# A change to a kernel

A Trainium2 kernel in raw Bass for eight cores. Each change is traced through the code before it is run; then its result is given, and at the end why.

## The kernel

This version passes the check below. Parts that the changes do not touch are left out, as marked.

~~~python
from contextlib import ExitStack
import concourse.bass as bass
from concourse import mybir
F32 = mybir.dt.float32
F32R = mybir.dt.float32r
ALU = mybir.AluOpType
ACT = mybir.ActivationFunctionType
AX = mybir.AxisListType
def vit_tower(
    nc: bass.Bass,
    xT_in: bass.AP,
    WT_in: bass.AP,
    pos_in: bass.AP,
    tok_in: bass.AP,
    Wqk_in: bass.AP,
    Wv_in: bass.AP,
    W_proj: bass.AP,
    b_proj: bass.AP,
    phiT_in: bass.AP,
    gT_in: bass.AP,
    bT_in: bass.AP,
    w1_in: bass.AP,
# ... lines 23 to 26 left out
):
    B, _, KC, TOK = xT_in.shape
    EMB = WT_in.shape[2]
    TT = TOK // 2
    TE = TT + TT % 2
    HEADS = 12
    HS = EMB // HEADS
    HG = 4
    GROUPS = HEADS // HG
    FC = 96
    NX = 2 * w1_in.shape[0]
    SJ = phiT_in.shape[2]
    SLOTS = 128 * SJ
    NPX = SLOTS // NX
    HID = w1_in.shape[3]
    HC = HID // 128
    CAUS = 3 * TT
    LOADED = pos_in.shape[0]
    SCALE = float(HS) ** -0.5
    FAR = 1.0e30
    EPS = 1e-5
    EPS_NORM = 1e-6
    PAIRS = NX // 2
    NW1, NW2 = 6, 5
    REST = EMB - 128
    YW = EMB + 1
    GE = NX // SJ
    assert TOK == 2 * TT and REST == 64 and GE % 2 == 0 and EMB == 2 * FC
    assert GE * NPX == 128 and B * NPX == 128 and B == 8
    ctx = ExitStack()
    with ctx:
        def sb(name, shape, dtype=F32):
            return ctx.enter_context(nc.sbuf_tensor(name, shape, dtype))
        def sbp(phase, name, shape, dtype=F32):
            return phase.enter_context(nc.sbuf_tensor(name, shape, dtype))
        def sem(name):
            return ctx.enter_context(nc.semaphore(name))
        def wait_past(eng, signal, value):
            if value > 0:
                eng.wait_ge(signal, value)
        ctx.enter_context(nc.allow_non_contiguous_dma(reason="rows of a token's features or of a patch"))
        ct_d = nc.dram_tensor("combine_scratch", (B, 128, SJ * TOK), F32, kind="Internal").ap()
        ps = ctx.enter_context(nc.psum_tensor("ps", [128, 8, 512], F32))
# ... lines 70 to 76 left out
        ew1 = [sb("ew1_0", [128, 3, HID])]
        early = [sb(f"early{u}", [128, max(KC * TOK, 3 * HID, 2 * HC * EMB)]) for u in range(3)]
        h2_all = sb("h2_all", [TT, B, 2, EMB])
        ein = [sb(f"ein{j}", [128, GE * YW]) for j in range(SJ)]
# ... lines 81 to 88 left out
        phase_a = ExitStack()
        ctx.enter_context(phase_a)
        mask = sbp(phase_a, "mask", [TT, CAUS])
        WT = early[0][:, 0:KC * EMB].rearrange("p (k e) -> p k e", k=KC)
        wqk = sbp(phase_a, "wqk", [LOADED, 2, GROUPS, 128])
        wv = sbp(phase_a, "wv", [LOADED, 2, EMB])
        wproj = sbp(phase_a, "wproj", [128, GROUPS, EMB])
        phiT = sbp(phase_a, "phiT", [FC, 2, SJ, 128])
        bproj = sbp(phase_a, "bproj", [LOADED, EMB])
# ... lines 98 to 107 left out
        st1 = sbp(phase_a, "st1", [TT, 2, 6])
        mv1 = sbp(phase_a, "mv1", [TT, 2, 2])
        ve1 = sbp(phase_a, "ve1", [TT, 2])
        rs1 = sbp(phase_a, "rs1", [TT, 2])
        xn1 = sbp(phase_a, "xn1", [LOADED, 2, EMB])
        xn1T = sbp(phase_a, "xn1T", [FC + 1, 2, TOK])
        qk_twice = sbp(phase_a, "qk_twice", [128, 2, GROUPS, TOK])
        q_high = sbp(phase_a, "q_high", [128, GROUPS, TOK], F32R)
        qT = sbp(phase_a, "qT", [128, GROUPS, TOK], F32R)
        k_high = sbp(phase_a, "k_high", [128, GROUPS, HG, TOK], F32R)
        k_rest = sbp(phase_a, "k_rest", [128, GROUPS, HG, TOK], F32R)
        vaug = sbp(phase_a, "vaug", [TT, 2, HEADS, 2 * HS])
        S = sbp(phase_a, "S", [TT, HEADS, CAUS])
        mn = sbp(phase_a, "mn", [TT, 2, HEADS])
        PT = sbp(phase_a, "PT", [TT, 3, HEADS, TT])
        den = sbp(phase_a, "den", [128, GROUPS, TOK])
        onT = sbp(phase_a, "onT", [128, GROUPS, TOK])
        st2 = sbp(phase_a, "st2", [TT, 2, 6])
        mv2 = sbp(phase_a, "mv2", [TT, 2, 2])
        ve2 = sbp(phase_a, "ve2", [TT, 2])
        rs2 = sbp(phase_a, "rs2", [TT, 2])
        xn2_all = sbp(phase_a, "xn2", [TT, 4, EMB + 1])
        def LT(i):
            return LT_all[i % 2]
        def Td(i):
            return Td_all[i % 2]
        def xn2(i):
            return xn2_all[:, 2 * (i % 2):2 * (i % 2) + 2, :]
        xn2T = sbp(phase_a, "xn2T", [FC, 2, TOK])
        slot_max = sbp(phase_a, "slot_max", [128, SJ])
        E = sbp(phase_a, "E", [TT, 2, SLOTS])
        rz = sbp(phase_a, "rz", [128, SJ])
        w1_loaded = [sem(f"w1_loaded{u}") for u in range(NW1)]
        w2_loaded = [sem(f"w2_loaded{u}") for u in range(NW2)]
        x_loaded = [sem(f"x_loaded{u}") for u in range(2)]
        WT_loaded = sem("WT_loaded")
        pos_loaded = sem("pos_loaded")
        wqk_loaded = sem("wqk_loaded")
        wv_loaded = sem("wv_loaded")
        phi_loaded = sem("phi_loaded")
        wproj_loaded = sem("wproj_loaded")
        cols_loaded = sem("cols_loaded")
        bproj_loaded = sem("bproj_loaded")
        pool_set = sem("pool_set")
        ident_set = sem("ident_set")
        mask_set = sem("mask_set")
        keys_cleared = sem("keys_cleared")
        dve_set = sem("dve_set")
        parity_ready = sem("parity_ready")
        rest_sign_ready = sem("rest_sign_ready")
        posb_ready = sem("posb_ready")
        phisq_ready = sem("phisq_ready")
        phisum_ready = sem("phisum_ready")
        phieps_ready = sem("phieps_ready")
        phirs_ready = sem("phirs_ready")
        phin_ready = sem("phin_ready")
        phisq = E[0:FC, :, :].rearrange("p c (j q) -> p c j q", j=SJ)
        posadd = xn1[:, :, :]
        def load_x(eng, i):
            eng.dma_start(xT[i % 2], xT_in[i]).then_inc(x_loaded[i % 2], 16)
        def load_w1(eng, p):
            eng.dma_start(ew1[p % NW1][:, :, :], w1_in[p]).then_inc(w1_loaded[p % NW1], 16)
        def load_w2(eng, p):
            eng.dma_start(ew2[p % NW2][:, :, :, :], w2_in[p]).then_inc(w2_loaded[p % NW2], 16)
        def setup_sp(sp):
            load_x(sp, 0)
            sp.dma_start(posb[:, :, :], pos_in).then_inc(pos_loaded, 16)
            sp.dma_start(wqk[:, :, :, :], Wqk_in).then_inc(wqk_loaded, 16)
            sp.dma_start(phiT[:, :, :, :], phiT_in).then_inc(phi_loaded, 16)
            load_x(sp, 1)
            sp.dma_start(wproj[:, :, :], W_proj).then_inc(wproj_loaded, 16)
        def setup_act(act):
            act.dma_start(WT[:, :, :], WT_in).then_inc(WT_loaded, 16)
            act.dma_start(posadd, tok_in).then_inc(pos_loaded, 16)
            act.dma_start(wv[:, :, :], Wv_in).then_inc(wv_loaded, 16)
            act.dma_start(bproj[:, :], b_proj).then_inc(bproj_loaded, 16)
            for dst, src in ((gT, gT_in), (bT, bT_in), (b1T, b1T_in)):
                act.dma_start(dst[:, :, :], src).then_inc(cols_loaded, 16)
# ... lines 186 to 191 left out
            pool.wait_ge(pool_set, 5)
            pool.affine_select(out=ident[:, :], in_=ident[:, :], compare_op=ALU.not_equal, fill=1.0,
                               base=0, pattern=[[-1, 128]], channel_multiplier=1).then_inc(ident_set, 1)
            for c in (0, 2):
                m = mask[:, c * TT:(c + 1) * TT]
                pool.affine_select(out=m, in_=m, compare_op=ALU.is_ge, fill=FAR, base=0,
                                   pattern=[[-1, TT]], channel_multiplier=1).then_inc(mask_set, 1)
            pool.memset(k_high[:, :, :, :].bitcast(F32), 0.0).then_inc(keys_cleared, 1)
            pool.memset(k_rest[:, :, :, :].bitcast(F32), 0.0).then_inc(keys_cleared, 1)
        def setup_phi_pool(pool):
            pool.wait_ge(phieps_ready, 1)
            pool.tensor_tensor(phirs[:, :, :].rearrange("f c p -> f (c p)"),
                               phisum[:, :, :].rearrange("f c p -> f (c p)"),
                               minus_half[0:FC, :], ALU.pow).then_inc(phirs_ready, 1)
        def setup_dve(dve):
            dve.memset(vaug[:, :, :, :], 1.0)
            dve.memset(xn1T[FC:FC + 1, 0, :], 1.0)
            dve.memset(xn2_all[:, :, EMB:], 1.0).then_inc(dve_set, 1)
            dve.wait_ge(ident_set, 1)
            dve.tensor_reduce(parity[:, :], ident[:, :].rearrange("p (s u r) -> p s u r", s=4, u=2)[:, :, 1, :],
                              AX.XY, ALU.add).then_inc(parity_ready, 1)
            dve.wait_ge(parity_ready, 1)
            dve.tensor_scalar(rest_sign[:, :], parity[:, :], -2.0, 1.0, ALU.mult, ALU.add).then_inc(rest_sign_ready, 1)
            dve.wait_ge(pos_loaded, 32)
            dve.tensor_tensor(posb[0:TT, :, :], posb[0:TT, :, :], posadd[0:TT, :, :], ALU.add).then_inc(posb_ready, 1)
        def setup_norms_act(act):
            act.wait_ge(phi_loaded, 16)
            for c in range(2):
                act.activation(phisq[:, c, :, :], phiT[:, c, :, :], ACT.Square).then_inc(phisq_ready, 1)
        def setup_norms_dve(dve):
            dve.wait_ge(phisq_ready, 2)
            for c in range(2):
                dve.tensor_reduce(phisum[:, c, :], phisq[:, c, :, :].rearrange("f j (p n) -> f p j n", p=NPX),
                                  AX.XY, ALU.add).then_inc(phisum_ready, 1)
            dve.wait_ge(phisum_ready, 2)
            dve.tensor_scalar(phisum[:, :, :], phisum[:, :, :], EPS_NORM, None, ALU.add).then_inc(phieps_ready, 1)
        def setup_phi_dve(dve):
            dve.wait_ge(phirs_ready, 1)
            for c in range(2):
                v_ = phiT[:, c, :, :].rearrange("f j (p n) -> f j p n", p=NPX)
                dve.tensor_tensor(v_, v_, phirs[:, c, :].unsqueeze(1).unsqueeze(3).broadcast_to([FC, SJ, NPX, GE]),
                                  ALU.mult).then_inc(phin_ready, 1)
        Z_ready = sem("Z_ready")
        h_ready = sem("h_ready")
# ... lines 236 to 245 left out
        q_high_ready = sem("q_high_ready")
        q_split = sem("q_split")
        k_high_ready = sem("k_high_ready")
        k_split = sem("k_split")
        k_split_pool = sem("k_split_pool")
        v_ready = sem("v_ready")
        v_copied = sem("v_copied")
        S_ready = sem("S_ready")
        S_masked = sem("S_masked")
        mn_ready = sem("mn_ready")
        P_ready = sem("P_ready")
        PT_ready = sem("PT_ready")
        PT_copied = sem("PT_copied")
        O_ready = sem("O_ready")
        rden_ready = sem("rden_ready")
        den_moved = sem("den_moved")
        onT_ready = sem("onT_ready")
        proj_ready = sem("proj_ready")
        h2_ready = sem("h2_ready")
        st2_ready = sem("st2_ready")
        mv2_ready = sem("mv2_ready")
        ve2_ready = sem("ve2_ready")
        rs2_ready = sem("rs2_ready")
        xn2_ready = sem("xn2_ready")
        xn2T_ready = sem("xn2T_ready")
        xn2T_copied = sem("xn2T_copied")
        LT_ready = sem("LT_ready")
        LT_copied = sem("LT_copied")
        smax_ready = sem("smax_ready")
        tpart_ready = sem("tpart_ready")
        tpartT_ready = sem("tpartT_ready")
# ... lines 277 to 286 left out
        CT_stored = [sem(f"CT_stored{u}") for u in range(2)]
        Xs_ready = sem("Xs_ready")
        rz_ready = sem("rz_ready")
        xs_ready = sem("xs_ready")
        ein_loaded = [sem(f"ein_loaded{j}") for j in range(SJ)]
        smax_last_ready = sem("smax_last_ready")
        Td_last_ready = sem("Td_last_ready")
        TdT_last_ready = sem("TdT_last_ready")
        E_last_ready = sem("E_last_ready")
        LAST = B - 1
        LAST_TURN_BANK = (5, 0, 1, 2)
        def seg(bank, width=TOK):
            return ps[:, bank, 0:2 * width].rearrange("p (c t) -> p c t", c=2)
        def head_keys(dst, g):
            return dst[32 * g:32 * (g + 1), :, g, :]
        SUM_ROWS = [HS + r % HS for r in range(2 * HS)]
        def weigh_bank(i, j):
            return 3 if j < 2 else 0 if i == LAST else 4
        def keep_busy(pe, bank, times):
            for _ in range(times):
                pe.matmul(ps[:, bank, 0:128], ident[:, :], ident[:, :], start=True, stop=True)
        class pe_att:
            @staticmethod
            def embed(pe, i, t):
                if t == 0:
                    if i == 0:
                        pe.wait_ge(WT_loaded, 16)
                    if i == 1:
                        pe.wait_ge(h_ready, 1)
                    pe.wait_ge(x_loaded[i % 2], (i // 2 + 1) * 16)
                    wait_past(pe, h2_ready, i - 1)
                for k in range(KC):
                    mm = pe.matmul(ps[0:TT, 3, t * EMB:(t + 1) * EMB], xT[i % 2][:, k, t * TT:(t + 1) * TT],
                                   WT[:, k, :], start=(k == 0), stop=(k == KC - 1))
                if t == 1:
                    mm.then_inc(Z_ready, 1)
            @staticmethod
            def turn(pe, i, src, bank, ready, done):
                if i == 0:
                    pe.wait_ge(ident_set, 1)
                pe.wait_ge(ready, i + 1)
                for t in range(2):
                    for c in range(2):
                        mm = pe.transpose(ps[0:FC, bank, c * TOK + t * TT:c * TOK + (t + 1) * TT],
                                          src[0:TT, t, c * FC:(c + 1) * FC], ident[0:TT, 0:TT])
                mm.then_inc(done, 1)
            @staticmethod
            def qk(pe, i, j):
                if j == 0:
                    if i == 0:
                        pe.wait_ge(wqk_loaded, 16)
                    pe.wait_ge(xn1T_copied, i + 1)
                    wait_past(pe, PT_copied, i * GROUPS)
                for c in range(2):
                    n = FC + 1 - c
                    mm = pe.matmul(ps[:, j, 0:TOK], wqk[0:n, c, j, :], xn1T[0:n, c, :], start=(c == 0), stop=(c == 1))
                mm.then_inc(qk_ready, 1)
            @staticmethod
            def v(pe, i):
                if i == 0:
                    pe.wait_ge(wv_loaded, 16)
                for t in range(2):
                    for c in range(2):
                        n = FC + 1 - c
                        mm = pe.matmul(ps[0:TT, 4, t * EMB:(t + 1) * EMB], xn1T[0:n, c, t * TT:(t + 1) * TT],
                                       wv[0:n, c, :], start=(c == 0), stop=(c == 1))
                mm.then_inc(v_ready, 1)
            @staticmethod
            def scores(pe, i, j):
# ... lines 356 to 359 left out
                else:
                    pe.wait_ge(S_masked, (i * GROUPS + j) * 2)
                for k, keys in enumerate((k_high, k_rest)):
                    pe.matmul(ps[0:TT, 0, 0:HG * TE], qT[:, j, 0:TT], keys[:, j, :, 0:TE],
                              start=(k == 0), stop=(k == 1))
                for k, keys in enumerate((k_high, k_rest)):
                    for g in range(0, HG, 2):
                        mm = pe.matmul(ps[0:TT, 1 + g // 2, :].rearrange("p (g t) -> p g t", g=2)[:, :, 0:TOK],
# ... lines 368 to 370 left out
            def probs_turn(pe, i, j):
                pe.wait_ge(P_ready, i * GROUPS + j + 1)
                if j == 0:
                    pe.wait_ge(S_masked, (i + 1) * GROUPS * 2)
                else:
                    pe.wait_ge(PT_copied, i * GROUPS + j)
                for c in range(3):
                    for g in range(HG):
                        mm = pe.transpose(ps[0:TT, c, g * TT:(g + 1) * TT],
                                          S[:, HG * j + g, c * TT:(c + 1) * TT], ident[0:TT, 0:TT])
                mm.then_inc(PT_ready, 1)
            @staticmethod
            def weigh(pe, i, part, embedded):
                pe.wait_ge(PT_copied, i * GROUPS + 2 + part)
                pe.wait_ge(v_copied, i + 1)
                if part == 0:
                    pe.wait_ge(h_ready, embedded)
                    wait_past(pe, h2_ready, i)
                elif i < LAST:
                    wait_past(pe, E_ready, 2 * i - 1)
                for j in ((0, 1), (2,))[part]:
                    o = ps[:, weigh_bank(i, j), (j % 2) * TOK:(j % 2 + 1) * TOK].rearrange("p (c t) -> p c t", c=2)
                    for g in range(HG):
                        pe.matmul(o[32 * g:32 * (g + 1)], vaug[:, 0, HG * j + g, :], PT[:, 0:2, HG * j + g, :],
                                  start=True, stop=False)
                    for g in range(HG):
                        mm = pe.matmul(o[32 * g:32 * (g + 1), 1, :], vaug[:, 1, HG * j + g, :], PT[:, 2, HG * j + g, :],
                                       start=False, stop=True)
                mm.then_inc(O_ready, 1)
            @staticmethod
            def proj(pe, i):
                if i == 0:
                    pe.wait_ge(wproj_loaded, 16)
                pe.wait_ge(onT_ready, 2 * (i + 1))
                for t in range(2):
                    for j in range(GROUPS):
                        mm = pe.matmul(ps[0:TT, 3, t * EMB:(t + 1) * EMB], onT[:, j, t * TT:(t + 1) * TT],
                                       wproj[:, j, :], start=(j == 0), stop=(j == GROUPS - 1))
                mm.then_inc(proj_ready, 1)
        class act_att:
            @staticmethod
            def turn(act, i, dst, bank, ready, done):
                act.wait_ge(ready, i + 1)
                act.activation(dst[0:FC, :, :], ps[0:FC, bank, 0:2 * TOK].rearrange("p (c t) -> p c t", c=2),
                               ACT.Copy).then_inc(done, 1)
            @staticmethod
            def qk(act, i):
                if i == 0:
                    act.wait_ge(keys_cleared, 1)
                    act.wait_ge(rest_sign_ready, 1)
                act.wait_ge(qk_spread, i + 1)
                wait_past(act, S_ready, i * GROUPS)
                act.activation(q_high[:, :, :], qk_twice[:, 0, :, :], ACT.Copy, scale=rest_sign[:, 0:1]
                               ).then_inc(q_high_ready, 1)
                for g in range(HG):
                    act.activation(head_keys(k_high, g), qk_twice[32 * g:32 * (g + 1), 1, :, :],
                                   ACT.Copy).then_inc(k_high_ready, 1)
            @staticmethod
            def v(act, i):
                act.wait_ge(v_ready, i + 1)
                if i == 0:
                    act.wait_ge(dve_set, 1)
                wait_past(act, O_ready, 2 * i)
                act.activation(vaug[:, :, :, 0:HS],
                               ps[0:TT, 4, 0:2 * EMB].rearrange("p (t n r) -> p t n r", t=2, r=HS),
                               ACT.Copy).then_inc(v_copied, 1)
            @staticmethod
            def probs(act, i, j):
                act.wait_ge(mn_ready, i * GROUPS + j + 1)
                for n in range(HG * j, HG * (j + 1)):
                    for t in range(2):
                        s = S[:, n, t * TT:(2 * t + 1) * TT]
                        p = act.activation(s, s, ACT.Exp, bias=mn[:, t, n:n + 1], scale=-1.0)
                p.then_inc(P_ready, 1)
            @staticmethod
            def probs_turn(act, i, j):
                act.wait_ge(PT_ready, i * GROUPS + j + 1)
                if j == 0:
                    wait_past(act, O_ready, 2 * i)
                act.activation(PT[:, :, HG * j:HG * (j + 1), :].rearrange("p c g t -> p c (g t)"),
                               ps[0:TT, 0:3, 0:HG * TT],
                               ACT.Copy).then_inc(PT_copied, 1)
        def layernorm_stats(dve, i, src, st, mv, src_ready, st_ready, mv_ready):
            dve.wait_ge(src_ready, i + 1)
            for t in range(2):
                s_ = dve.bn_stats(st[:, t, :], src[:, t, :])
            s_.then_inc(st_ready, 1)
            dve.wait_ge(st_ready, i + 1)
            dve.memset(spare[:, :], 0.0)
            for t in range(2):
                s_ = dve.bn_aggr(mv[:, t, :], st[:, t, :])
            s_.then_inc(mv_ready, 1)
        class dve_att:
            @staticmethod
            def embed(dve, i):
                dve.wait_ge(Z_ready, i + 1)
                wait_past(dve, hb_ready, i)
                if i == 0:
                    dve.wait_ge(posb_ready, 1)
                dve.tensor_tensor(h[:, :, :], ps[0:TT, 3, 0:2 * EMB].rearrange("p (t e) -> p t e", t=2),
                                  posb[0:TT, :, :], ALU.add).then_inc(h_ready, 1)
                layernorm_stats(dve, i, h, st1, mv1, h_ready, st1_ready, mv1_ready)
            @staticmethod
            def norm1(dve, i):
                dve.wait_ge(rs1_ready, i + 1)
                wait_past(dve, xn1T_ready, i)
                for t in range(2):
                    s_ = dve.tensor_scalar(xn1[0:TT, t, :], h[:, t, :], mv1[:, t, 0:1], rs1[:, t:t + 1],
                                           ALU.subtract, ALU.mult)
                s_.then_inc(xn1_ready, 1)
            @staticmethod
            def spread(dve, i, part):
                first, second = ([u * HS + r % HS for r in range(2 * HS)] for u in range(2))
                if part == 0:
                    dve.wait_ge(qk_ready, i * GROUPS + 2)
                    for j, rows_ in ((0, first), (1, second)):
                        dve.stream_shuffle(qk_twice[:, :, j, :], ps[:, 0:2, 0:TOK], rows_)
                else:
                    dve.wait_ge(qk_ready, i * GROUPS + 3)
                    for qk, rows_ in ((0, first), (1, second)):
                        m = dve.stream_shuffle(qk_twice[:, qk, 2, :], ps[:, 2, 0:TOK], rows_)
                    m.then_inc(qk_spread, 1)
            @staticmethod
            def k(dve, i):
                wait_past(dve, S_ready, i * GROUPS)
                if i == 0:
                    dve.wait_ge(keys_cleared, 2)
# ... lines 498 to 504 left out
                dve.scalar_tensor_tensor(out=qT[:, :, :], in0=qk_twice[:, 0, :, :], scalar=parity[:, 0:1],
                                         in1=q_high[:, :, :], op0=ALU.mult, op1=ALU.add).then_inc(q_split, 1)
            @staticmethod
            def softmax(dve, i, j):
                n = i * GROUPS + j + 1
                s = S[:, HG * j:HG * (j + 1), :]
                dve.wait_ge(S_ready, n)
                if n == 1:
                    dve.wait_ge(mask_set, 2)
                wait_past(dve, PT_ready, i * GROUPS)
                dve.scalar_tensor_tensor(out=s[:, :, 0:TT],
                                         in0=ps[0:TT, 0, 0:HG * TE].rearrange("p (g t) -> p g t", g=HG)[:, :, 0:TT],
                                         scalar=-SCALE, in1=mask[:, 0:TT].unsqueeze(1).broadcast_to([TT, HG, TT]),
                                         op0=ALU.mult, op1=ALU.add).then_inc(S_masked, 1)
                dve.scalar_tensor_tensor(out=s[:, :, TT:],
                                         in0=ps[0:TT, 1:3, :].rearrange("p b (g t) -> p (b g) t", g=2)[:, :, 0:TOK],
                                         scalar=-SCALE, in1=mask[:, TT:].unsqueeze(1).broadcast_to([TT, HG, TOK]),
                                         op0=ALU.mult, op1=ALU.add).then_inc(S_masked, 1)
                dve.wait_ge(S_masked, 2 * n)
                for t in range(2):
                    m = dve.tensor_reduce(mn[:, t, HG * j:HG * (j + 1)], s[:, :, t * TT:(2 * t + 1) * TT], AX.X,
                                          ALU.min)
                m.then_inc(mn_ready, 1)
            @staticmethod
            def weigh(dve, i, part):
                js = (slice(0, 2), slice(2, 3))[part]
                n = 2 * i + part + 1
                o = ps[:, weigh_bank(i, 2 * part), 0:(js.stop - js.start) * TOK].rearrange("p (j t) -> p j t", t=TOK)
                dve.wait_ge(O_ready, n)
                dve.stream_shuffle(den[:, js, :], o, SUM_ROWS).then_inc(den_moved, 1)
                dve.wait_ge(den_moved, n)
                dve.reciprocal(den[:, js, :], den[:, js, :]).then_inc(rden_ready, 1)
                dve.wait_ge(rden_ready, n)
                wait_past(dve, proj_ready, i)
                dve.tensor_tensor(onT[:, js, :], o, den[:, js, :], ALU.mult).then_inc(onT_ready, 1)
            @staticmethod
            def resid(dve, i):
                dve.wait_ge(proj_ready, i + 1)
                dve.wait_ge(hb_ready, i + 1)
                dve.tensor_tensor(h2_all[:, i, :, :], ps[0:TT, 3, 0:2 * EMB].rearrange("p (t e) -> p t e", t=2),
                                  hb[:, :, :], ALU.add).then_inc(h2_ready, 1)
                layernorm_stats(dve, i, h2_all[:, i, :, :], st2, mv2, h2_ready, st2_ready, mv2_ready)
            @staticmethod
            def norm2(dve, i):
                dve.wait_ge(rs2_ready, i + 1)
                wait_past(dve, Xs_ready, (i - 1) * 4)
                for t in range(2):
                    s_ = dve.tensor_scalar(xn2(i)[:, t, 0:EMB], h2_all[:, i, t, :], mv2[:, t, 0:1], rs2[:, t:t + 1],
                                           ALU.subtract, ALU.mult)
                s_.then_inc(xn2_ready, 1)
        def pool_heads(i):
            return 1 if i == 0 else 3
        def pool_heads_through(i):
            return 1 + 3 * i
        def pool_k(pool, i):
            wait_past(pool, S_ready, i * GROUPS)
            pool.wait_ge(qk_spread, i + 1)
            for g in range(pool_heads(i)):
                pool.wait_ge(k_high_ready, i * HG + g + 1)
                pool.tensor_tensor(head_keys(k_rest, g), qk_twice[32 * g:32 * (g + 1), 1, :, :],
                                   head_keys(k_high, g), ALU.subtract).then_inc(k_split_pool, 1)
                pool.wait_ge(k_split_pool, pool_heads_through(i) - pool_heads(i) + g + 1)
        def pool_rstd(pool, i, mv, ve, rs, mv_ready, ve_ready, rs_ready, reader):
            pool.wait_ge(mv_ready, i + 1)
            pool.tensor_tensor(ve[:, :], mv[:, :, 1], eps_ln[0:TT, 0:2], ALU.add).then_inc(ve_ready, 1)
            pool.wait_ge(ve_ready, i + 1)
            wait_past(pool, reader, i)
            pool.tensor_tensor(rs[:, :], ve[:, :], minus_half[0:TT, 0:2], ALU.pow).then_inc(rs_ready, 1)
        def logits_bank(i, k):
            return k if i == B - 1 else (6, 7, 5, 4)[k]
        def tokmax_bank(i):
            return 7 if i == B - 1 else 4 if i == B - 2 else 5
# ... lines 577 to 593 left out
            def tokmax_turn(pe, i):
                pe.wait_ge(tpart_ready, i + 1)
                for t in range(2):
                    mm = pe.transpose(ps[0:TT, tokmax_bank(i), t * 128:(t + 1) * 128], tok_part[:, t * TT:(t + 1) * TT],
                                      ident[:, :])
                mm.then_inc(tpartT_ready, 1)
            @staticmethod
            def tokmax_spread(pe, i):
                pe.wait_ge(tdiag_ready, i + 1)
                for t in range(2):
                    mm = pe.matmul(ps[:, tokmax_bank(i), 256 + t * TT:256 + (t + 1) * TT], ones[:, :], tok_diag[:, t, :],
                                   start=True, stop=True)
                mm.then_inc(tbc_ready, 1)
            @staticmethod
            def shifted_turn(pe, i, embedded):
                pe.wait_ge(Td_first_ready, i + 1)
                pe.wait_ge(Td_ready, 2 * (i + 1))
                pe.wait_ge(LT_copied, (i + 1) * 4)
                pe.wait_ge(xn1T_copied, embedded)
                for t in range(2):
                    for j in range(SJ):
                        mm = pe.transpose(ps[0:TT, 4 + 2 * t + j // 4, (j % 4) * 128:(j % 4 + 1) * 128],
                                          Td(i)[:, j, t * TT:(t + 1) * TT], ident[:, :])
                    mm.then_inc(TdT_ready, 1)
            @staticmethod
            def last_turn(pe, k):
                pe.wait_ge(Td_last_ready, k + 1)
                for t in range(2):
                    for u in range(2):
                        mm = pe.transpose(ps[0:TT, LAST_TURN_BANK[k], (2 * t + u) * 128:(2 * t + u + 1) * 128],
                                          Td(LAST)[:, 2 * k + u, t * TT:(t + 1) * TT], ident[:, :])
                mm.then_inc(TdT_last_ready, 1)
# ... lines 626 to 641 left out
            def logits(act, i, k):
                act.wait_ge(LT_ready, i * 4 + k + 1)
                if k == 0:
                    wait_past(act, U_ready, i - 1)
                    wait_past(act, tpart_ready, i - 1)
                act.activation(LT(i)[:, 2 * k:2 * k + 2, :], seg(logits_bank(i, k)), ACT.Copy).then_inc(LT_copied, 1)
            @staticmethod
            def spread(act, i):
                act.wait_ge(tbc_ready, i + 1)
                wait_past(act, U_ready, i)
                act.activation(tok_bc[:, :], ps[:, tokmax_bank(i), 256:256 + TOK], ACT.Copy).then_inc(tbc_copied, 1)
            @staticmethod
            def combine(act, i):
                act.wait_ge(U_ready, i + 1)
                act.activation(Td(i)[:, :, :], Td(i)[:, :, :], ACT.Exp).then_inc(CT_ready, 1)
            @staticmethod
            def dispatch(act, i):
                wait_past(act, Xs_ready, i * 4)
                for t in range(2):
                    act.wait_ge(TdT_ready, 2 * i + t + 1)
                    act.activation(E[:, t, :], ps[0:TT, 4 + 2 * t:6 + 2 * t, :].rearrange("p k n -> p (k n)"),
                                   ACT.Exp).then_inc(E_ready, 1)
            @staticmethod
            def last_dispatch(act, k):
                act.wait_ge(TdT_last_ready, k + 1)
                act.wait_ge(Xs_ready, LAST * 4)
                act.activation(E[:, :, 2 * k * 128:2 * (k + 1) * 128],
                               ps[0:TT, LAST_TURN_BANK[k], :].rearrange("p (t n) -> p t n", t=2),
                               ACT.Exp).then_inc(E_last_ready, 1)
            @staticmethod
            def rows(act, i, k):
                act.wait_ge(rz_ready, i * 4 + k + 1)
                o = seg(6 + k % 2, EMB + 1)
                for u in range(2):
                    j = 2 * k + u
                    wait_past(act, ein_loaded[j], i * 16)
                    x_ = act.activation(xs[:, j, :], o[:, u, 0:EMB], ACT.Copy, scale=rz[:, j:j + 1])
                x_.then_inc(xs_ready, 1)
        SLOT_PARTS = (slice(0, SJ // 2), slice(SJ // 2, 3 * SJ // 4), slice(3 * SJ // 4, SJ))
        class dve_moe:
            @staticmethod
            def slotmax(dve, i, part):
                js = SLOT_PARTS[part]
                dve.wait_ge(LT_copied, i * 4 + 2 + part)
                dve.tensor_reduce(slot_max[:, js], LT(i)[:, js, :], AX.X, ALU.max).then_inc(smax_ready, 1)
            @staticmethod
            def shift(dve, i, part):
                js = SLOT_PARTS[part]
                dve.wait_ge(smax_ready, 3 * i + part + 1)
                wait_past(dve, TdT_ready, 2 * (i - 1))
                wait_past(dve, CT_stored[i % 2], i // 2 * 16)
                dve.tensor_tensor(Td(i)[:, js, :], LT(i)[:, js, :],
                                  slot_max[:, js].unsqueeze(2).broadcast_to([128, js.stop - js.start, TOK]),
                                  ALU.subtract).then_inc(Td_ready, 1)
            @staticmethod
            def last_shift(dve, k):
                js = slice(2 * k, 2 * k + 2)
                dve.wait_ge(LT_copied, LAST * 4 + k + 1)
                dve.tensor_reduce(slot_max[:, js], LT(LAST)[:, js, :], AX.X, ALU.max).then_inc(smax_last_ready, 1)
                dve.wait_ge(smax_last_ready, k + 1)
                if k == 0:
                    dve.wait_ge(CT_stored[LAST % 2], LAST // 2 * 16)
                dve.tensor_tensor(Td(LAST)[:, js, :], LT(LAST)[:, js, :],
                                  slot_max[:, js].unsqueeze(2).broadcast_to([128, 2, TOK]),
                                  ALU.subtract).then_inc(Td_last_ready, 1)
            @staticmethod
            def tokpart(dve, i):
                wait_past(dve, tpartT_ready, i)
                dve.tensor_reduce(tok_part[:, :], LT(i)[:, :, :].rearrange("p j t -> p t j"), AX.X,
                                  ALU.max).then_inc(tpart_ready, 1)
            @staticmethod
            def tokmax(dve, i):
                dve.wait_ge(tpartT_ready, i + 1)
                dve.tensor_reduce(tok_max[:, :], ps[0:TT, tokmax_bank(i), 0:256].rearrange("p (t n) -> p t n", t=2), AX.X,
                                  ALU.max).then_inc(tmax_ready, 1)
                dve.wait_ge(tmax_ready, i + 1)
                for t in range(2):
                    d = dve.tensor_scalar(tok_diag[:, t, :], ident[0:TT, 0:TT], tok_max[:, t:t + 1], None,
                                          ALU.mult)
                d.then_inc(tdiag_ready, 1)
            @staticmethod
            def dispatch(dve, i, k):
                n = i * 4 + k + 1
                dve.wait_ge(Xs_ready, n)
                dve.reciprocal(rz[:, 2 * k:2 * k + 2], seg(6 + k % 2, EMB + 1)[:, :, EMB]).then_inc(rz_ready, 1)
        PE_ORDER = ["a.s0", "n.spread", "n.x3", "e.embed0", "a.s1", "e.embed1", "m.turn2", "a.s2", "m.l0", "a.p0",
                    "m.l1", "a.p1", "m.l2", "m.l3", "a.p2", "e.turn1", "a.w0", "m.dturn", "e.q0", "e.q1", "e.q2",
                    "a.w1", "m.x0", "m.x1", "a.proj", "m.tokmax", "e.v", "m.x2"]
        ACT_ORDER = ["n.spread", "a.s0", "n.x3", "m.turn2", "m.before", "a.s1", "m.l0", "a.p0", "a.s2", "m.l1",
                     "a.p1", "m.l2", "m.l3", "e.turn1", "a.p2", "m.dturn", "e.qk", "m.x0", "m.x1", "e.v", "m.x2"]
        DVE_ORDER = ["a.s0", "n.x3", "m.norm2", "a.s1", "a.s2", "e.embed", "e.norm1", "m.slot0", "m.slot1",
                     "m.shift1", "m.slot2", "m.shift2", "a.weigh0", "e.spread0", "e.spread1", "a.weigh1", "m.x0",
                     "m.x1", "m.tokpart", "e.k", "m.tokmax", "a.proj", "m.x2"]
        PE_LAST = ["a.s0", "n.spread", "n.x3", "a.s1", "m.turn2", "a.s2", "m.l0", "a.p0", "m.l1", "a.p1", "m.l2",
# ... lines 736 to 738 left out
        ACT_LAST = ["n.spread", "a.s0", "n.x3", "m.turn2", "m.before", "a.s1", "m.l0", "a.p0", "a.s2", "m.l1", "a.p1",
                    "m.l2", "m.l3", "a.p2", "m.dturn", "m.x0", "m.x1", "m.x2", "z.turn2", "m.x3", "z.l0", "z.l1",
                    "z.d0", "z.l2", "z.x0", "z.d1", "m.spread", "z.l3", "z.x1", "z.d2", "z.d3", "z.x2", "z.x3"]
        DVE_LAST = ["a.s0", "n.x3", "m.norm2", "a.s1", "a.s2", "m.slot0", "m.slot1", "m.shift1", "m.slot2",
# ... lines 743 to 875 left out
        def pool_combine(pool, i):
            pool.wait_ge(tbc_copied, i + 1)
            pool.wait_ge(LT_copied, (i + 1) * 4)
            if i == LAST:
                pool.wait_ge(TdT_last_ready, 4)
            else:
                pool.wait_ge(TdT_ready, 2 * (i + 1))
            pool.tensor_tensor(Td(i)[:, :, :], LT(i)[:, :, :],
                               tok_bc[:, :].unsqueeze(1).broadcast_to([128, SJ, TOK]),
                               ALU.subtract).then_inc(U_ready, 1)
        def pool_shift(pool, i):
            js = SLOT_PARTS[0]
            pool.wait_ge(smax_ready, 3 * i + 1)
            wait_past(pool, TdT_ready, 2 * (i - 1))
            wait_past(pool, CT_stored[i % 2], i // 2 * 16)
            pool.tensor_tensor(Td(i)[:, js, :], LT(i)[:, js, :],
                               slot_max[:, js].unsqueeze(2).broadcast_to([128, js.stop - js.start, TOK]),
                               ALU.subtract).then_inc(Td_first_ready, 1)
# ... lines 894 to 913 left out
        def move_xs(sp, i, k):
            sp.wait_ge(xs_ready, i * 4 + k + 1)
            for j in (2 * k, 2 * k + 1):
                sp.dma_start(ein[j][i:128:B, 0:GE * EMB], xs[:, j, :]
                             ).then_inc(ein_loaded[j], 16)
        def store_combine(sp, i):
            sp.wait_ge(CT_ready, i + 1)
            sp.dma_start(ct_d[i], Td(i)[:, :, :].rearrange("p j t -> p (j t)")).then_inc(CT_stored[i % 2], 16)
        def all_turns(eng, run, last=(), setup_phi=None):
            run(eng, -1, "e")
            if setup_phi is not None:
                setup_phi(eng)
            run(eng, 0, "ae")
            for i in range(1, B - 1):
                run(eng, i, "aem")
            run(eng, B - 1, "am", *last)
        phase_a.close()
        NT = 3
        NY = 2
        STAT_LEAD = 14
        BATCHES = [range(0, 2), range(2, GE)] + [range(j * GE, (j + 1) * GE) for j in range(1, SJ)]
# ... lines 935 to 944 left out
        STORED = B - 2
# ... lines 946 to 969 left out
        def turn_bank(p):
            return p % 2
        def hidden_bank(p, u):
            return 2 + 2 * (p % 2) + u
        def out_bank(p):
            return 6 + p % 2
        def rows(n):
            return ein[n // GE][:, n % GE * EMB:(n % GE + 1) * EMB]
        def store_outputs(sp, p):
            sp.wait_ge(Y_copied, p + 1)
            if 2 * p % GE == 0:
                sp.wait_ge(ones_set, 2 * p // GE + 1)
            for u in range(2):
                n = 2 * p + u
                sp.dma_start(cys[n // GE][n % GE:128:GE, :, 0:EMB], ys[p % NY][:, u, :]).then_inc(ys_moved[p % NY], 16)
        class pe_expert:
            @staticmethod
            def turn(pe, p):
                pe.wait_ge(ehn_ready, 2 * (p + 1))
                wait_past(pe, ehT_ready, p - 1)
                e = 2 * p % GE
                for c in range(3):
                    mm = pe.transpose(ps[:, turn_bank(p), c * 128:(c + 1) * 128],
                                      ein[2 * p // GE][:, e * EMB + c * 128:e * EMB + (c + 1) * 128], ident[:, :])
                mm.then_inc(eh_turned, 1)
# ... lines 995 to 1029 left out
            def hidden(act, p):
                act.wait_ge(H_ready, p + 1)
                wait_past(act, Y_ready, p - 1)
                for u in range(2):
                    for m in range(HC):
                        g = act.activation(hid[p % 2][:, u, m, :], ps[:, hidden_bank(p, u), m * 128:(m + 1) * 128],
                                           ACT.Gelu, bias=b1T[:, m, 2 * p + u:2 * p + u + 1])
                g.then_inc(hid_ready, 1)
        class dve_expert:
            @staticmethod
            def stats(dve, n):
                if n % GE == 0:
                    dve.wait_ge(ein_loaded[n // GE], B * 16)
                dve.bn_stats(est[:, n, :], rows(n)).then_inc(est_ready, 1)
            @staticmethod
            def moments(dve, g):
                dve.wait_ge(est_ready, BATCHES[g].stop)
                dve.memset(spare[:, :], 0.0)
                for n in BATCHES[g]:
                    s_ = dve.bn_aggr(emv[:, n, :], est[:, n, :])
                s_.then_inc(emv_ready, 1)
            @staticmethod
            def norm(dve, n):
                dve.wait_ge(ers_ready, next(g for g, ns in enumerate(BATCHES) if n in ns) + 1)
                dve.tensor_scalar(rows(n), rows(n), emv[:, n, 0:1], ers[:, n:n + 1], ALU.subtract,
                                  ALU.mult).then_inc(ehn_ready, 1)
            @staticmethod
            def turned(dve, p):
                if p == 0:
                    dve.wait_ge(cols_loaded, 3 * 16)
                dve.wait_ge(eh_turned, p + 1)
                wait_past(dve, H_ready, p - NT + 1)
                for c in range(3):
                    e = dve.tensor_scalar(ehT[p % NT][:, c, :], ps[:, turn_bank(p), c * 128:(c + 1) * 128],
                                          gT[:, c, p:p + 1], bT[:, c, p:p + 1], ALU.mult, ALU.add)
                e.then_inc(ehT_ready, 1)
            @staticmethod
            def outputs(dve, p):
                dve.wait_ge(Y_ready, p + 1)
                wait_past(dve, ys_moved[p % NY], p // NY * 32)
                dve.tensor_copy(ys[p % NY][:, :, :].rearrange("q u e -> q (u e)"),
                                ps[:, out_bank(p), 0:2 * EMB]).then_inc(Y_copied, 1)
            @staticmethod
            def ones_column(dve, j):
                dve.memset(cys[j][:, :, EMB:YW], 1.0).then_inc(ones_set, 1)
            @staticmethod
            def bias(dve, j):
                for u in range(NY):
                    dve.wait_ge(ys_moved[u], (j + 1) * (GE // 2 // NY) * 32)
                if j == 0:
                    dve.wait_ge(b2_loaded, 16)
                dve.tensor_tensor(cys[j][:, :, 0:EMB], cys[j][:, :, 0:EMB],
                                  b2q[:, j, :].unsqueeze(1).broadcast_to([128, B, EMB]), ALU.add).then_inc(biased, 1)
        def pool_rstd_rows(pool, g):
            ns = slice(BATCHES[g].start, BATCHES[g].stop)
            pool.wait_ge(emv_ready, g + 1)
            pool.tensor_tensor(eve[:, ns], emv[:, ns, 1], eps_ln[:, 0:len(BATCHES[g])], ALU.add).then_inc(eve_ready, 1)
            pool.wait_ge(eve_ready, g + 1)
            pool.tensor_tensor(ers[:, ns], eve[:, ns], minus_half[:, 0:len(BATCHES[g])], ALU.pow).then_inc(ers_ready, 1)
        def combine_pe(pe, i, js):
            for t in range(2):
                for j in js:
                    if t == 0:
                        pe.wait_ge(biased, j + 1)
                    mm = pe.matmul(ps[0:TT, combine_bank(i) + t, 0:YW], CT_all[i][:, j, t * TT:(t + 1) * TT],
                                   cys[j][:, i, :], start=(j == 0), stop=(j == SJ - 1))
            if js.stop == SJ:
                mm.then_inc(comb_ready, 1)
        def combine_bank(i):
            return 2 * (i % 4)
        def combine_dve(dve, i):
            o = ps[0:TT, combine_bank(i):combine_bank(i) + 2, :]
            dve.wait_ge(comb_ready, i + 1)
            dve.reciprocal(crd[:, i, :], o[:, :, EMB]).then_inc(crd_ready, 1)
            dve.wait_ge(crd_ready, i + 1)
            for t in range(2):
                r_ = dve.scalar_tensor_tensor(out=h2_all[:, i, t, :], in0=o[:, t, 0:EMB], scalar=crd[:, i, t:t + 1],
                                              in1=h2_all[:, i, t, :], op0=ALU.mult, op1=ALU.add)
            r_.then_inc(out_ready, 1)
# ... lines 1109 to 1195 left out
            def _(act):
                setup_act(act)
                all_turns(act, run_act, [ACT_LAST])
                act.wait_ge(ident_set, 1)
                act.wait_ge(cols_loaded, 3 * 16)
                act.activation(gelu_first[:, :], ident[:, 0:1], ACT.Gelu)
                for p in range(PAIRS):
                    act_expert.hidden(act, p)
                    if p == 3:
                        act_moe.spread(act, LAST)
                for i in range(STORED, B):
                    act_moe.combine(act, i)
# ... lines 1208 to 1256 left out
            def _(pool):
                setup_pool(pool)
                all_turns(pool, run_pool, setup_phi=setup_phi_pool)
                pool_rstd_rows(pool, 0)
                pool_rstd_rows(pool, 1)
                pool_combine(pool, LAST - 1)
                pool_rstd_rows(pool, 2)
                pool_combine(pool, LAST)
                for g in range(3, len(BATCHES)):
                    pool_rstd_rows(pool, g)
CORES = 8
PATCH = 16
HALF = 96
ROWS = 128
LOADED = 112
def lay_out(inputs):
# ... lines 1273 to 1286 left out
    half = (side * side + 2) // 2
    def columns(a, part):
        a = np.asarray(a)
        return a.T.reshape(a.shape[1] // part, part, a.shape[0]).transpose(1, 0, 2)
    wa = np.asarray(inputs['L0_attn_W_attn'])
    by_head = np.arange(2 * emb).reshape(2, 3, 4, emb // 12)
    blocks = np.stack([by_head[0, 0:2], by_head[1, 0:2], by_head[:, 2]]).transpose(0, 2, 1, 3).reshape(-1)
    def with_bias(w, bias):
        first = np.asarray(bias).reshape(1, 1, -1)
        return in_full(np.concatenate([w, np.concatenate([first, np.zeros_like(first)], axis=1)], axis=0))
    def in_full(a):
        return np.pad(a, [(0, LOADED - a.shape[0])] + [(0, 0)] * (a.ndim - 1))
    pos = np.pad(np.asarray(inputs['L0_tok_pos_embed'])[0], ((1, 0), (0, 0)))
    tok = np.concatenate([np.asarray(inputs['cls_tok'])[0], np.asarray(inputs['L0_tok_cls_token'])[0],
                          np.tile(np.asarray(inputs['L0_tok_b'])[None, :], (side * side, 1))], axis=0)
# ... lines 1302 to 1306 left out
    shared = {
# ... lines 1308 to 1313 left out
        'b_proj': in_full(np.tile(np.asarray(inputs['L0_attn_b_proj'])[None, :], (half, 1))),
# ... lines 1315 to 1322 left out
        'b2': np.tile(np.asarray(inputs['L0_ffn_b2']).reshape(groups, per_group, emb).transpose(1, 0, 2), (npx, 1, 1)),
# ... lines 1324 to 1327 left out
def kernel(**inputs):
# ... lines 1329 to 1336 left out
    args = [nc.dram_tensor("in_xT", xs[0].shape, F32, kind="ExternalInput").ap()]
    for name, a in shared.items():
        args.append(nc.dram_tensor(f"in_{name}", a.shape, F32, kind="ExternalInput").ap())
    args.append(nc.dram_tensor("out", (images, tokens, emb), F32, kind="ExternalOutput").ap())
# ... lines 1341 to 1345 left out
~~~

## The check

Each version is built for the chip and then run in the instruction-level simulator with its race detector on. The run must end, and the outputs must be finite and agree with the reference within bounds. A version can fail by a data race, a semaphore race, a deadlock, NaN or inf, wrong values, a read of memory that it has not written, or a refusal by the build. The simulator fills memory that was never written with NaN and refuses most reads of bytes that still belong to an earlier tile. The race detector takes semaphore waits and drains, with what follows from them, as order. Queue order serves between TensorE's matmuls and transposes, except in the row-tile case below; on another engine it does not order a compute instruction's write after an earlier compute instruction's read, whatever the distance. It also counts as data races, when nothing orders them, two engines on one PSUM bank and 32-partition quadrant, reads included; two matmuls from different row tiles of one tiling mode into one bank and quadrant; and two Pool instructions in which different Q7 cores both read or both write the same 16 partitions, the cores being counted from each operand's start partition. A wait on an engine's compute instruction covers its earlier compute instructions. Most reads of SBUF or PSUM bytes last written under another tensor's name are refused, padding included.

## Change 1, to the kernel above

~~~diff
--- before.py
+++ after.py
@@ -51,6 +51,7 @@
     REST = EMB - 128
     YW = EMB + 1
     GE = NX // SJ
+    DEN_BLOCKS = (-(-2 * TOK // 32), -(-TOK // 32))
     assert TOK == 2 * TT and REST == 64 and GE % 2 == 0 and EMB == 2 * FC
     assert GE * NPX == 128 and B * NPX == 128 and B == 8
     ctx = ExitStack()
@@ -120,7 +121,9 @@
         S = sbp(phase_a, "S", [TT, HEADS, CAUS])
         mn = sbp(phase_a, "mn", [TT, 2, HEADS])
         PT = sbp(phase_a, "PT", [TT, 3, HEADS, TT])
-        den = sbp(phase_a, "den", [128, GROUPS, TOK])
+        den = [sbp(phase_a, f"den{part}", [128, blocks, 32]) for part, blocks in enumerate(DEN_BLOCKS)]
+        rden = [sbp(phase_a, f"rden{part}", [128, blocks, 32]) for part, blocks in enumerate(DEN_BLOCKS)]
+        rcol = [sbp(phase_a, f"rcol{part}", [128, blocks]) for part, blocks in enumerate(DEN_BLOCKS)]
         onT = sbp(phase_a, "onT", [128, GROUPS, TOK])
         st2 = sbp(phase_a, "st2", [TT, 2, 6])
         mv2 = sbp(phase_a, "mv2", [TT, 2, 2])
@@ -153,6 +156,7 @@
         mask_set = sem("mask_set")
         keys_cleared = sem("keys_cleared")
         dve_set = sem("dve_set")
+        ps_set = sem("ps_set")
         parity_ready = sem("parity_ready")
         rest_sign_ready = sem("rest_sign_ready")
         posb_ready = sem("posb_ready")
@@ -204,6 +208,7 @@
                                phisum[:, :, :].rearrange("f c p -> f (c p)"),
                                minus_half[0:FC, :], ALU.pow).then_inc(phirs_ready, 1)
         def setup_dve(dve):
+            dve.memset(ps[:, 0:5, 192:512], 1.0).then_inc(ps_set, 1)
             dve.memset(vaug[:, :, :, :], 1.0)
             dve.memset(xn1T[FC:FC + 1, 0, :], 1.0)
             dve.memset(xn2_all[:, :, EMB:], 1.0).then_inc(dve_set, 1)
@@ -258,6 +263,8 @@
         PT_copied = sem("PT_copied")
         O_ready = sem("O_ready")
         rden_ready = sem("rden_ready")
+        dcol_ready = sem("dcol_ready")
+        rcol_ready = sem("rcol_ready")
         den_moved = sem("den_moved")
         onT_ready = sem("onT_ready")
         proj_ready = sem("proj_ready")
@@ -299,7 +306,6 @@
             return ps[:, bank, 0:2 * width].rearrange("p (c t) -> p c t", c=2)
         def head_keys(dst, g):
             return dst[32 * g:32 * (g + 1), :, g, :]
-        SUM_ROWS = [HS + r % HS for r in range(2 * HS)]
         def weigh_bank(i, j):
             return 3 if j < 2 else 0 if i == LAST else 4
         def keep_busy(pe, bank, times):
@@ -310,6 +316,7 @@
             def embed(pe, i, t):
                 if t == 0:
                     if i == 0:
+                        pe.wait_ge(ps_set, 1)
                         pe.wait_ge(WT_loaded, 16)
                     if i == 1:
                         pe.wait_ge(h_ready, 1)
@@ -529,14 +536,22 @@
             def weigh(dve, i, part):
                 js = (slice(0, 2), slice(2, 3))[part]
                 n = 2 * i + part + 1
-                o = ps[:, weigh_bank(i, 2 * part), 0:(js.stop - js.start) * TOK].rearrange("p (j t) -> p j t", t=TOK)
+                bank, blocks, width = weigh_bank(i, 2 * part), DEN_BLOCKS[part], (js.stop - js.start) * TOK
                 dve.wait_ge(O_ready, n)
-                dve.stream_shuffle(den[:, js, :], o, SUM_ROWS).then_inc(den_moved, 1)
+                dve.transpose(den[part][:, :, :].rearrange("p b c -> p (b c)"), ps[:, bank, 0:32 * blocks]
+                              ).then_inc(den_moved, 1)
                 dve.wait_ge(den_moved, n)
-                dve.reciprocal(den[:, js, :], den[:, js, :]).then_inc(rden_ready, 1)
+                dve.tensor_scalar(rcol[part][:, :], den[part][:, :, HS], 1e-30, None, ALU.max).then_inc(dcol_ready, 1)
+                dve.wait_ge(dcol_ready, n)
+                dve.reciprocal(rcol[part][:, :], rcol[part][:, :]).then_inc(rcol_ready, 1)
+                dve.wait_ge(rcol_ready, n)
+                dve.transpose(rden[part][:, :, :], rcol[part][:, :].unsqueeze(2).broadcast_to([128, blocks, 32])
+                              ).then_inc(rden_ready, 1)
                 dve.wait_ge(rden_ready, n)
                 wait_past(dve, proj_ready, i)
-                dve.tensor_tensor(onT[:, js, :], o, den[:, js, :], ALU.mult).then_inc(onT_ready, 1)
+                dve.tensor_tensor(onT[:, js, :].rearrange("p j t -> p (j t)"), ps[:, bank, 0:width],
+                                  rden[part][:, :, :].rearrange("p b c -> p (b c)")[:, 0:width],
+                                  ALU.mult).then_inc(onT_ready, 1)
             @staticmethod
             def resid(dve, i):
                 dve.wait_ge(proj_ready, i + 1)
~~~

### Trace

**Step 1. Hunks in order.**
- `DEN_BLOCKS` is new: the 32-column blocks covering 2*TOK and TOK columns.
- SBUF `den` [128, GROUPS, TOK] becomes `den0/den1` and `rden0/rden1` [128, blocks, 32], plus `rcol0/rcol1` [128, blocks].
- Semaphore `ps_set` is added. `setup_dve` starts with a memset of `ps[:, 0:5, 192:512]` to 1.0.
- Semaphores `dcol_ready` and `rcol_ready` are added.
- `SUM_ROWS` is removed.
- `pe_att.embed` waits for `ps_set` at i=0, t=0.
- `dve_att.weigh` replaces shuffle, wide reciprocal and multiply with transpose, clamp, small reciprocal, transpose and multiply. It touches bank 3 (part 0) and bank 4 or 0 (part 1).

**Step 2. What is TOK?** `half = (side*side + 2)//2`, so TOK = side²+2 and TOK is even. `LOADED = 112` holds TT rows, so TOK ≤ 224. One bank holds two runs of TOK, and `weigh` places the third in another bank, which fits 3*TOK > 512. Side 14 gives TOK = 198, TT = 99, TE = 100; side 13 gives 171, which is odd. Thus `DEN_BLOCKS` = (ceil(396/32), ceil(198/32)) = (13, 7), covering 416 and 224 columns. The value of side itself is in left-out lines, but these shapes point to 14.

**Step 3. Are the padding columns written before they are read?** PE `weigh` writes o[32g:32g+32] for g = 0..3, so all 128 partitions, columns 0:396 for part 0 and 0:198 for part 1. The transpose reads 396:416 of bank 3 and 198:224 of bank 4, or of bank 0 at i=7. The memset covers 192:512 of banks 0 to 4 on every partition, so both ranges fall inside it. Later PE writes (scores, v, logits) may replace those bytes on some rows with finite values. The same tensor name `ps` is used throughout. The memset line closes the never-written question.

**Step 4. Is the memset ordered with PE?** It is the first line of `setup_dve` and increments `ps_set`. `embed` at i=0, t=0 waits for 1 before its first matmul, and later PE instructions follow that wait. A `keep_busy` burst placed before `embed` in the left-out `run_pe` or PE block could collide in a bank, but no printed line places one there. ACT reads PSUM only after PE semaphores, and Pool does not use it. DVE does its memset with no wait before it, so no cycle forms. The operand is fp32, and VectorE may write 4-byte dtypes to PSUM, as the Trainium skill's "PSUM — Partial Sum Buffer" states.

**Step 5. Does the memset disturb accumulation?** VectorE writes do not alter the written-bits. The matmuls of `weigh` use start=True first on each 32-row group, and those of `embed` have start at k=0. The 1.0 values are never added to a result through these lines.

**Step 6. Arithmetic of the first transpose.** The same skill's "VectorE: DVE Perf Modes" says DVE transposes independent 32×32 blocks. So den[32g+c, b, r] = ps[32g+r, 32b+c]. Reading r = HS = 16 gives row 32g+16. `vaug` has HS values and then ones in columns 16..31, so this row is the sum for head g, token column 32b+c. First trip, part 0, block 0, c=5: the sum of column 5. Block 12, c=11: column 395, the last real one; c=12..31 are padding. `SUM_ROWS` took rows 16..31 before, all equal sums. The value is the same.

**Step 7. Clamp and reciprocal.** `max(..., 1e-30)` keeps padding positive. Real sums include exp(0) = 1 from the row minimum, so the clamp leaves them alone. Could padding overflow? 1/1e-30 = 1e30 is finite in fp32. A NaN in padding would need a NaN or unwritten source, which step 3 excludes. The call form `(x, const, None, op)` also occurs for `phisum`.

**Step 8. Second transpose.** The input is rcol[p, b] broadcast over 32, shape [128, blocks, 32] with innermost step 0. Block b gives rden[32g+r, b, c] = rcol[32g+c, b], whatever r. That is 1/sum for head g and column 32b+c on all 32 rows. The read of repeated elements is a source, and the output names each element once. fp32 and 32-wide blocks match on both sides. The Trainium skill does not say that a zero-step source is refused in a transpose. A small doubt about the builder stays.

**Step 9. The multiply.** `onT[:, js, :]` flattened is 396 or 198 columns; PSUM `0:width` and `rden[:, 0:width]` match. One PSUM input and one SBUF input is legal for VectorE. The column order j*198+t is the same as in `o`. Padding never reaches `onT`.

**Step 10. Same-engine read-after-write.** Counts for i=0: part 0 n=1, part 1 n=2; i=3: 7, 8; i=7: 15, 16. Each of `den_moved`, `dcol_ready`, `rcol_ready`, `rden_ready` gets one increment per call and one wait at n right after. Both parts share them, in order weigh0, weigh1. DVE_ORDER has `a.weigh0` before `a.weigh1`. Nothing else increments them. The chain is complete.

**Step 11. Write-after-read on reused buffers.** den[part] at i+1: its reader, the clamp, was waited for through `dcol_ready`. rcol[part]: its last reader, the second transpose, was waited for by `rden_ready`. rden[part]: its reader is the multiply, with no direct wait. Before rden[0] is rewritten for i=1, DVE waits `den_moved` at 3, an increment by an instruction after the i=0 multiply. A wait on a later compute instruction covers the engine's earlier compute instructions, so the read is ordered.

**Step 12. PSUM bank sharing.** The first read waits `O_ready` at n. The last read is still the multiply with `onT_ready`. PE writes bank 3 again in `proj` after `onT_ready` ≥ 2(i+1), and bank 4 in `e.v`, after `a.proj` in PE_ORDER. The four extra instructions fall between the same two guards. For i=7, bank 0 follows `proj` in the same way as far as the orders print.

**Step 13. Are removed names still used?** `SUM_ROWS` had one printed use, replaced here. `den` is used only in `weigh` in the printed lines.

**Step 14. Space.** Removed: 3*198*4 = 2376 B. Added: 2*(1664+896) + 52 + 28 = 5200 B. Growth is 2824 B per partition in phase A. Large allocations at lines 81 to 88 and 98 to 107 are left out, so the total cannot be formed. This is a real residual risk, since many phase-A tensors are big.

**Step 15. Weighing.** No printed line leads to a fault. The riskiest new access is the padded transpose read of `ps[:, bank, 0:32 * blocks]`, closed by `dve.memset(ps[:, 0:5, 192:512], 1.0)` with `pe.wait_ge(ps_set, 1)`. Remaining doubts are the unseen space total, an unseen `keep_busy` before `embed`, and the builder's view of the broadcast transpose. The forecast is that the version passes.

Verdict before the run: it passes the check (chance of passing: 77 in 100).

### Result

The version passed the check. It also gave the right result on a Trainium2 chip.

## Why change 1 passed

A near version failed with a data race:

~~~text
PsumBankConflict: PSUM bank conflict (core 0): PE WRITE(ps) and the earlier DVE WRITE(ps) both use PSUM bank 3, partitions 0-31, and nothing orders them: the earlier instruction is DVE instruction #1 and engine PE is only synchronized with DVE instructions through #0.
Prior Instruction I-4235 : DVE Memset out=[dt.float32@ps_set+192:[[4096, 128], [512, 5], [1, 320]]] mode=Const constant=1065353216 
[cut]
~~~

From that version to this one:

~~~diff
--- before.py
+++ after.py
@@ -157,4 +157,5 @@
         keys_cleared = sem("keys_cleared")
         dve_set = sem("dve_set")
+        ps_set = sem("ps_set")
         parity_ready = sem("parity_ready")
         rest_sign_ready = sem("rest_sign_ready")
@@ -208,5 +209,5 @@
                                minus_half[0:FC, :], ALU.pow).then_inc(phirs_ready, 1)
         def setup_dve(dve):
-            dve.memset(ps[:, 0:5, 192:512], 1.0)
+            dve.memset(ps[:, 0:5, 192:512], 1.0).then_inc(ps_set, 1)
             dve.memset(vaug[:, :, :, :], 1.0)
             dve.memset(xn1T[FC:FC + 1, 0, :], 1.0)
@@ -263,4 +264,5 @@
         O_ready = sem("O_ready")
         rden_ready = sem("rden_ready")
+        dcol_ready = sem("dcol_ready")
         rcol_ready = sem("rcol_ready")
         den_moved = sem("den_moved")
@@ -315,4 +317,5 @@
                 if t == 0:
                     if i == 0:
+                        pe.wait_ge(ps_set, 1)
                         pe.wait_ge(WT_loaded, 16)
                     if i == 1:
@@ -539,5 +542,7 @@
                               ).then_inc(den_moved, 1)
                 dve.wait_ge(den_moved, n)
-                dve.reciprocal(rcol[part][:, :], den[part][:, :, HS]).then_inc(rcol_ready, 1)
+                dve.tensor_scalar(rcol[part][:, :], den[part][:, :, HS], 1e-30, None, ALU.max).then_inc(dcol_ready, 1)
+                dve.wait_ge(dcol_ready, n)
+                dve.reciprocal(rcol[part][:, :], rcol[part][:, :]).then_inc(rcol_ready, 1)
                 dve.wait_ge(rcol_ready, n)
                 dve.transpose(rden[part][:, :, :], rcol[part][:, :].unsqueeze(2).broadcast_to([128, blocks, 32])
~~~

The place most exposed is the start of `setup_dve`. `dve.memset(ps[:, 0:5, 192:512], 1.0)` gives the rounded-up blocks a defined value before the first transpose reads them, but it is a DVE write to banks that PE also fills.

In the near version it carried no increment, and PE waited for none. The message pairs a PE write with the DVE Memset in PSUM bank 3, partitions 0-31, and says PE knew DVE only through #0 while the memset is #1. Bank 3 is also where `embed` writes; that its first matmul is the PE side is likely, since the message does not print the PE instruction. The differing lines that set this order are `.then_inc(ps_set, 1)` and `pe.wait_ge(ps_set, 1)` ahead of that matmul. The rule is in the check's text and the PSUM skill page: two engines on one bank and quadrant need an order, whatever the columns.

The rest holds by the code. Row `HS` of each 32-row group holds the sum, the second transpose spreads its reciprocal over the 32 rows, and only `0:width` reaches `onT`. Each dependent DVE step waits at `n`. The added clamp keeps padding positive before the reciprocal. No printed run shows the clamp's absence failing: the race was reported first.

The trace in hindsight. Step 4 decided it: it set the memset against PE and closed it with the `ps_set` pair, exactly what the near version lacked.

Step 12 is false in "The four extra instructions fall between the same two guards": each call of `weigh` went from three DVE instructions to five, so two more lie between one `O_ready` wait and its `onT_ready`; four is the sum over both parts.

Step 2 rested on a guess: side is not printed, and a third run in another bank does not prove 3*TOK > 512. Steps 3, 6, 9 and 14 take 198, 13 and 7 from it.

The pass settles for this version the open doubts on space, an earlier `keep_busy` and the broadcast source of the transpose. The separate chip run gave the right result too.

To carry over. When a setup memset on one engine is added over PSUM banks that TensorE fills, check that it, or a later compute instruction or drain of that engine, increments a semaphore and that TensorE waits for it before its first write there, even at other columns; then check that its range covers every padding column read.
